# Router front end reworked: logits summed on TensorE and kept in PSUM, per-choice counting, and a five-part one-hot schedule

A Trainium2 kernel in raw Bass, reviewed for correctness before it was run.

## The reference

~~~python
import numpy as np
import jax
import jax.numpy as jnp
def _softmax(x, axis=-1):
    return jax.nn.softmax(x, axis=axis)
def _gelu(x):
    return jax.nn.gelu(x, approximate=True)
def _silu(x):
    return jax.nn.silu(x)
def _sigmoid(x):
    return jax.nn.sigmoid(x)
def _layernorm(x, axis=-1, eps=1e-05):
    m = jnp.mean(x, axis=axis, keepdims=True)
    v = jnp.var(x, axis=axis, keepdims=True)
    return (x - m) / jnp.sqrt(v + eps)
def _scatter_add(tgt, idx, src, axis=0):
    return tgt.at[idx].add(src)
def _segment_sum(src, seg, n):
    return jax.ops.segment_sum(src, seg, n)
kernel_name = 'mk_adaln_ffn_d1_seqx_r2_fff9f0'
def setup_inputs(seed: int=0):
    np.random.seed(seed)
    _w = jnp.asarray
    def _rec_inputs():
        import jax
        import jax.numpy as jnp
        _rk = jax.random.key(seed)
        x = -0.0003929 + 0.9999 * jax.random.normal(jax.random.fold_in(_rk, 1), (4, 1024, 512), jnp.float32)
        _lenS = 1024 - jax.random.randint(jax.random.fold_in(_rk, 7), (4,), 0, max(1, 1024 // 4) + 1, jnp.int32)
        _lenS2 = 1024 - jax.random.randint(jax.random.fold_in(_rk, 8), (4,), 0, max(1, 1024 // 4) + 1, jnp.int32)
        cond_256 = -0.0209273 + 1.04763 * jax.random.normal(jax.random.fold_in(_rk, 11), (4, 128), jnp.float32)
        return (x, cond_256)
    x, cond_256 = _rec_inputs()
    def _L0_cond_setup():
        import jax, jax.numpy as jnp
        import numpy as np
        EPS = 1e-08
        def hamilton(q1, q2):
            w1, x1, y1, z1 = (q1[..., i, :] for i in range(4))
            w2, x2, y2, z2 = (q2[..., i, :] for i in range(4))
            w = w1 * w2 - x1 * x2 - y1 * y2 - z1 * z2
            x = w1 * x2 + x1 * w2 + y1 * z2 - z1 * y2
            y = w1 * y2 - x1 * z2 + y1 * w2 + z1 * x2
            z = w1 * z2 + x1 * y2 - y1 * x2 + z1 * w2
            return jnp.stack([w, x, y, z], axis=-2)
        def _normalize(q):
            return q / jnp.sqrt(jnp.sum(q * q, axis=0, keepdims=True) + EPS)
        key = jax.random.key(seed)
        k1, k2, k3, k4 = jax.random.split(key, 4)
        B, T, d_model = (4, 2048, 512)
        quat_dim = d_model // 4
        x = jax.random.normal(k1, (B, T, d_model), dtype=jnp.float32)
        q_left = jax.random.normal(k2, (4, quat_dim), dtype=jnp.float32)
        q_right = jax.random.normal(k3, (4, quat_dim), dtype=jnp.float32)
        spectral_gate = jax.random.uniform(k4, (1, 1, 1, quat_dim), dtype=jnp.float32)
        return {'x': x, 'q_left': q_left, 'q_right': q_right, 'spectral_gate': spectral_gate}
    _L0_cond_all = _L0_cond_setup()
    _L0_cond_in = {k: v for k, v in _L0_cond_all.items() if k in ('q_right', 'spectral_gate')}
    del _L0_cond_all
    def _L0_ffn_setup():
        import jax, jax.numpy as jnp
        import numpy as np
        E = 8
        K = 2
        D = 512
        H = 2048
        CAP_FACTOR = 1.0
        key = jax.random.key(seed)
        ks = jax.random.split(key, 5)
        x = jax.random.normal(ks[0], (4, 1024, D), jnp.float32)
        gate_w = jax.random.normal(ks[1], (E, D), jnp.float32) * 0.02
        fc1_w = jax.random.normal(ks[2], (E, H, D), jnp.float32) * 0.02
        fc1_b = jnp.zeros((E, 1, H), jnp.float32)
        fc2_w = jax.random.normal(ks[3], (E, H, D), jnp.float32) * 0.02
        fc2_b = jnp.zeros((E, 1, D), jnp.float32)
        return {'x': x, 'gate_w': gate_w, 'fc1_w': fc1_w, 'fc1_b': fc1_b, 'fc2_w': fc2_w, 'fc2_b': fc2_b}
    _L0_ffn_all = _L0_ffn_setup()
    _L0_ffn_in = {k: v for k, v in _L0_ffn_all.items() if k in ('gate_w', 'fc1_w', 'fc1_b', 'fc2_w', 'fc2_b')}
    del _L0_ffn_all
    return {'x': x, 'cond_256': cond_256, 'L0_cond_q_right': _L0_cond_in['q_right'], 'L0_cond_spectral_gate': _L0_cond_in['spectral_gate'], 'L0_ffn_gate_w': _L0_ffn_in['gate_w'], 'L0_ffn_fc1_w': _L0_ffn_in['fc1_w'], 'L0_ffn_fc1_b': _L0_ffn_in['fc1_b'], 'L0_ffn_fc2_w': _L0_ffn_in['fc2_w'], 'L0_ffn_fc2_b': _L0_ffn_in['fc2_b']}
def reference(x, cond_256, L0_cond_q_right, L0_cond_spectral_gate, L0_ffn_gate_w, L0_ffn_fc1_w, L0_ffn_fc1_b, L0_ffn_fc2_w, L0_ffn_fc2_b):
    import jax
    import jax.numpy as jnp
    def _L0_cond_ref(x, q_left, q_right, spectral_gate):
        import jax, jax.numpy as jnp
        import numpy as np
        EPS = 1e-08
        def hamilton(q1, q2):
            w1, x1, y1, z1 = (q1[..., i, :] for i in range(4))
            w2, x2, y2, z2 = (q2[..., i, :] for i in range(4))
            w = w1 * w2 - x1 * x2 - y1 * y2 - z1 * z2
            x = w1 * x2 + x1 * w2 + y1 * z2 - z1 * y2
            y = w1 * y2 - x1 * z2 + y1 * w2 + z1 * x2
            z = w1 * z2 + x1 * y2 - y1 * x2 + z1 * w2
            return jnp.stack([w, x, y, z], axis=-2)
        def _normalize(q):
            return q / jnp.sqrt(jnp.sum(q * q, axis=0, keepdims=True) + EPS)
        B, T, d_model = x.shape
        quat_dim = d_model // 4
        x_quat = x.reshape(B, T, 4, quat_dim)
        x_spectral = jnp.fft.fft(x_quat, axis=1)
        x_filtered = jnp.fft.ifft(x_spectral * spectral_gate, axis=1).real.astype(x.dtype)
        q_left_n = _normalize(q_left)
        q_right_n = _normalize(q_right)
        conj_sign = jnp.array([1.0, -1.0, -1.0, -1.0], dtype=x.dtype)[:, None]
        q_right_conj = q_right_n * conj_sign
        x_right = hamilton(x_filtered, q_right_conj)
        x_rotated = hamilton(q_left_n, x_right)
        return x_rotated.reshape(B, T, d_model)
    def _L0_ffn_ref(x, gate_w, fc1_w, fc1_b, fc2_w, fc2_b):
        import jax, jax.numpy as jnp
        import numpy as np
        E = 8
        K = 2
        D = 512
        H = 2048
        CAP_FACTOR = 1.0
        B, S, Dm = x.shape
        xf = x.reshape(-1, Dm)
        N = xf.shape[0]
        cap = int(K * CAP_FACTOR * ((N + E - 1) // E))
        logits = xf @ gate_w.T
        scores = jax.nn.softmax(logits, axis=-1)
        topv, topi = jax.lax.top_k(scores, K)
        gates = topv / jnp.sum(topv, axis=-1, keepdims=True)
        offset = jnp.zeros((E,), jnp.int32)
        locs = []
        for j in range(K):
            mask = jax.nn.one_hot(topi[:, j], E, dtype=jnp.int32)
            loc_in = jnp.cumsum(mask, axis=0) - 1 + offset[None, :]
            locs.append(jnp.take_along_axis(loc_in, topi[:, j:j + 1], axis=1)[:, 0])
            offset = offset + mask.sum(axis=0)
        loc = jnp.stack(locs, axis=1)
        valid = loc < cap
        flat_idx = jnp.where(valid, topi * cap + loc, 0)
        w = valid.astype(xf.dtype)
        disp = jnp.zeros((E * cap, Dm), xf.dtype)
        disp = disp.at[flat_idx.reshape(-1)].add((xf[:, None, :] * w[:, :, None]).reshape(-1, Dm))
        de = disp.reshape(E, cap, Dm)
        h = jax.nn.relu(jnp.einsum('ecd,ehd->ech', de, fc1_w) + fc1_b)
        eo = jnp.einsum('ech,ehd->ecd', h, fc2_w) + fc2_b
        gathered = eo.reshape(E * cap, Dm)[flat_idx]
        out = jnp.sum(gathered * (gates * w)[:, :, None], axis=1)
        return out.reshape(B, S, Dm)
    x = x + _L0_ffn_ref(_L0_cond_ref(x, cond_256, L0_cond_q_right, L0_cond_spectral_gate), L0_ffn_gate_w, L0_ffn_fc1_w, L0_ffn_fc1_b, L0_ffn_fc2_w, L0_ffn_fc2_b)
    return x
_drawn_inputs = setup_inputs
def setup_inputs(seed=0):
    import zlib
    import numpy as np
    out = dict(_drawn_inputs(seed))
    spreads = {'L0_ffn_fc1_b': (0.0, 0.1), 'L0_ffn_fc2_b': (0.0, 0.1)}
    factors = {}
    for name, (base, spread) in spreads.items():
        noise = np.random.default_rng([zlib.crc32(name.encode()), seed]).standard_normal(out[name].shape)
        drawn = base * np.exp(spread * noise) if base else spread * noise
        out[name] = jnp.asarray(drawn.astype(out[name].dtype))
    for name, factor in factors.items():
        out[name] = (out[name] * factor).astype(out[name].dtype)
    return out
~~~

## The kernel before

This version passed the check below.

Parts that the change does not touch are left out, as marked.

~~~python
from contextlib import ExitStack
import concourse.bass as bass
from concourse import mybir
F32 = mybir.dt.float32
F32R = mybir.dt.float32r
I32 = mybir.dt.int32
BF16 = mybir.dt.bfloat16
ACT = mybir.ActivationFunctionType
ALU = mybir.AluOpType
X = mybir.AxisListType.X
ds = bass.ds
P = 128
def program(nc, x, cond, q_right, spectral, gate_w, fc1_w, fc1_b, fc2_w, fc2_b, out):
    B, S, D = x.shape
    E, H, _ = fc1_w.shape
    TOKENS = B * S
    TOPK = 2
    CAP = TOPK * (TOKENS // E)
    Q = D // P
    TJ = TOKENS // P
    HT = H // P
    SLAB = 512
    SB = SLAB // P
    BLOCKS = E * CAP // P
    GROUPS = HT // 2
    STEPS = 2 * HT
    UNIT = SLAB // 2
    XC = 4
    CHUNKS = TJ // XC
    XBUF = 4
    LAG = 3
    UNITS = CHUNKS * Q
    JH = TJ // 2
    BLK = 32
    W1_DMAS = P // BLK
    SKIP = 2 * TOKENS
    APART = 16
    A22, A11, A12, S1, S2, S3, S4 = range(7)
    B11, B21, T2, T3, T1, T4, B22 = range(7)
    FIRST_ORDER = (B11, B21, T2, T1, T3, T4, B22)
    NEXT_ORDER = (B11, T1, T2, B21, T3, T4, B22)
    BANK_C11, BANK_P5 = 1, 2
    EO = (4, 0)
    ROWS1 = 12
    KEPT = 3
    PHASE2 = (13, 14, 15, 12) + tuple(range(12))
    VERSIONS = STEPS - KEPT
# ... lines 48 to 54 left out
    slots_dram = nc.dram_tensor("slots_dram", [2, 2, P, D], F32, kind="Internal").ap()
    gates_dram = nc.dram_tensor("gates_dram", [TOKENS * E, 1], F32, kind="Internal").ap()
    ctx = ExitStack()
    with ctx:
        def sb(name, shape, dt=F32, where=ctx):
            return where.enter_context(nc.sbuf_tensor(name, shape, dt))
        def sem(name):
            return ctx.enter_context(nc.semaphore(name))
# ... lines 63 to 92 left out
        qn = sb("qn", [P, 2, Q], where=early)
        sign = sb("sign", [P, 2, Q, Q], where=early)
        spread = sb("spread", [P, 2, Q, Q], where=early)
        factor = sb("factor", [P, 2, Q, Q], where=early)
        rot_terms = sb("rot_terms", [P, Q, Q, Q], where=early)
        gwT = sb("gwT", [P, Q, E], where=early)
        grot = sb("grot", [P, Q, E], where=early)
        grot_terms = sb("grot_terms", [P, Q, E, Q], where=early)
        grot_hl = sb("grot_hl", [P, Q, 2 * E], F32R, where=early)
        lg = sb("lg", [P, TJ, E], where=early)
        j1 = sb("j1", [P, TJ], BF16, where=early)
        part_i = sb("part_i", [P, 1], I32, where=early)
        part_f = sb("part_f", [P, 1], where=early)
        first_i = sb("first_i", [P, E], I32, where=early)
        first_f = sb("first_f", [P, E], where=early)
        spaced = sb("spaced", [P, BLOCKS, 2], BF16, where=early)
        ones = sb("ones", [P, P], where=early)
        before = sb("before", [P, P], where=early)
        carry = sb("carry", [P, TOPK * E, TJ], where=early)
        dl = sb("dl", [P, TJ, E], where=early)
        ex = sb("ex", [P, TJ, E], where=early)
# ... lines 114 to 150 left out
        diag = rows[:, 0:2, :].rearrange("p b (k n) -> p (b k) n", n=P)
        x_upper = x_turned[:, :, :, :].rearrange("p b q n -> p (b q n)").rearrange("p (u j n) -> p u j n", u=2, j=Q)
        slab_rows = (rows[:, :, :], h1[:, ROWS1:ROWS1 + SB, :])
        ps = ctx.enter_context(nc.psum_tensor("ps", [P, 8, SLAB], F32))
        eo = ps[:, 0:Q, :]
        hp = ps[:, 4:6, :]
        wp_all = ps[:, 6, :]
        xp_all = ps[:, 7, :]
        xth = ps[:, :, :].rearrange("p a (b n) -> p (a b) n", b=2)
        logits_hl = xp_all.rearrange("p (j a e) -> p j a e", a=2, e=E)
        ahead_ps = hp[:, 0, 0:TOPK * E]
        token_ps = hp[:, 0, 0:2 * BLOCKS].rearrange("p (a q) -> p a q", a=2)
        small_ps = wp_all[:, 0:9]
        gw_ps = wp_all[:, 16:16 + Q * E]
        b1_ps = wp_all[:, P:P + E * HT]
        small_in, gw_in, b1_in = sem("small_in"), sem("gw_in"), sem("b1_in")
        x_in0 = [sem(f"x_in0_{q}") for q in range(Q)]
        x_in = [x_in0] + [[sem(f"x_in{c}_{n}") for n in range(2 if c == 1 else 1)] for c in range(1, CHUNKS)]
        x0_in = [sem(f"x0_in{b}") for b in range(2 * SB)]
        out_init = sem("out_init")
        w1_in = [sem(f"w1_in{t}") for t in range(2)]
# ... lines 172 to 212 left out
        def last_step(v):
            e, n = v // VERSIONS, v % VERSIONS
            return e * STEPS + (n if n < HT - KEPT else n + KEPT)
        def load_cut(eng, to, rows_128, arrived):
            cut = rows_128.rearrange("(hq r) (k dq c) -> dq r k hq c", r=BLK, k=Q, c=BLK)
            for dq in range(W1_DMAS):
                part = to[dq * BLK:(dq + 1) * BLK, :].rearrange("r (k hq c) -> r k hq c", k=Q, c=BLK)
                eng.dma_start(part, cut[dq]).then_inc(arrived, 16)
        def await_step(eng, N):
            if N % HT == HT - 1:
# ... lines 223 to 227 left out
        def _(sp):
            sp.dma_start(small[0:Q, :], cond).then_inc(small_in, 16)
            sp.dma_start(small[Q:2 * Q, :], q_right).then_inc(small_in, 16)
            sp.dma_start(small[2 * Q:2 * Q + 1, :], spectral.rearrange("a b c d -> (a b c) d")).then_inc(small_in, 16)
            sp.dma_start(gw_nat[:, :], gate_w).then_inc(gw_in, 16)
            for q in range(Q):
                sp.dma_start(x_all[:, 0:XC, q * P:(q + 1) * P], x_tiles[:, 0:XC, q * P:(q + 1) * P]).then_inc(x_in0[q], 16)
            for n in range(2):
                half = slice(n * D // 2, (n + 1) * D // 2)
                sp.dma_start(x_all[:, XC:2 * XC, half], x_tiles[:, XC:2 * XC, half]).then_inc(x_in[1][n], 16)
            for c in range(2, CHUNKS):
                tiles = slice(XC * c, XC * (c + 1))
                sp.dma_start(x_all[:, tiles, :], x_tiles[:, tiles, :]).then_inc(x_in[c][0], 16)
            sp.dma_start(b1_nat[:, :], fc1_b.rearrange("e a (t p) -> (e a t) p", p=P)).then_inc(b1_in, 16)
            def load_w1(G):
                for t in range(2):
                    if G:
                        sp.wait_ge(w1_T, 2 * (G - 1) + t + 1)
                    row = (2 * G + t) * P
                    load_cut(sp, w1_raw[:, t, :], w1_rows[row:row + P, :], w1_in[t])
            def load_w2(v):
                if v >= 3:
                    sp.wait_ge(w2_ready, v - 2)
                e, n = v // VERSIONS, v % VERSIONS
                row = (e * HT + (n if n < HT else PHASE2[n - HT + KEPT])) * P
                sp.dma_start(w2_raw[:, v % 3, :], w2_rows[row:row + P, :]).then_inc(w2_in[v % 3], 16)
            def cut_x(V):
                sp.wait_ge(cut_out[V % 2], 16 * (V // 2 + 1))
                for bb in range(2):
                    load_cut(sp, x_blk[:, V % 2 * 2 + bb, :], slots_dram[V % 2, bb], cut_in[V % 2])
            load_w1(0)
            for v in range(3):
                load_w2(v)
            for c in range(CHUNKS):
                tiles = slice(XC * c, XC * (c + 1))
                for arrived in x_in[c]:
                    sp.wait_ge(arrived, 16)
                sp.dma_start(out_tiles[:, tiles, :], x_all[:, tiles, :]).then_inc(out_init, 16)
            load_w1(1)
            load_w1(2)
            cut_x(0)
            cut_x(1)
            for e in range(E):
                last = e == E - 1
                for g in range(GROUPS):
                    G, N = e * GROUPS + g, e * STEPS + 2 * g
                    if not last and g == (2 if e else 4):
                        cut_x(4 * e + 3)
                    if e < E - 2 and g == (5 if e else 6):
                        cut_x(4 * e + 4)
                    if e < E - 2 and g == (6 if e else 7):
# ... lines 279 to 285 left out
                for tile in range(HT):
                    N = e * STEPS + HT + tile
# ... lines 288 to 292 left out
        def _(pool):
            chain = [0]
            def link(ins):
                chain[0] += 1
                ins.then_inc(pool_chain, 1)
                pool.wait_ge(pool_chain, chain[0])
            link(pool.memset(ident[:, :], 0.0))
            pool.affine_select(out=ident[:, :], in_=ident[:, :], compare_op=ALU.not_equal, fill=1.0, base=0,
                               pattern=[[-1, P]], channel_multiplier=1).then_inc(consts_ready, 1)
            link(pool.memset(sign[:, :, :, :], 1.0))
            NEGATIVE = (((0, 1), (0, 2), (0, 3), (1, 2), (2, 3), (3, 1)), ((1, 0), (1, 2), (2, 0), (2, 3), (3, 0), (3, 1)))
            for a in range(2):
                for i, j in NEGATIVE[a]:
                    ins = pool.memset(sign[:, a, i, j:j + 1], -1.0)
            ins.then_inc(signs_ready, 1)
            pool.iota(part_i[:, :], pattern=[[0, 1]], base=0, channel_multiplier=1)
            pool.iota(j1[:, :], pattern=[[1, TJ]], base=1, channel_multiplier=0, allow_small_or_imprecise_dtypes=True)
            pool.iota(first_i[:, :], pattern=[[-1, E]], base=E, channel_multiplier=0)
            pool.iota(expert_i[:, :], pattern=[[1, E], [0, BLOCKS // E]], base=0, channel_multiplier=0).then_inc(consts_ready, 1)
            pool.iota(spaced[:, :, :], pattern=[[APART, E], [1, BLOCKS // E], [0, 2]], base=0, channel_multiplier=0,
                      allow_small_or_imprecise_dtypes=True)
            pool.iota(value[:, :, :], pattern=[[1, P], [0, 2]], base=1, channel_multiplier=0,
                      allow_small_or_imprecise_dtypes=True)
            link(pool.memset(ones[:, :], 1.0))
            link(pool.memset(carry[:, :, :], 1.0))
            pool.memset(carry[:, :, 0:1], 0.0)
            pool.affine_select(out=before[:, :], in_=ones[:, :], compare_op=ALU.is_gt, fill=0.0, base=0,
                               pattern=[[1, P]], channel_multiplier=-1).then_inc(consts_ready, 1)
            mx, v2 = st[:, 0, :], st[:, 3, :]
            pool.wait_ge(masked, 1)
            pool.tensor_tensor(dl[:, :, :], score[:, :, :], mx.unsqueeze(2).to_broadcast([P, TJ, E]), ALU.subtract
                               ).then_inc(shifted, 1)
            pool.wait_ge(exps_ready, 1)
            link(pool.tensor_tensor(ex_sums[:, :, 0:4], ex[:, :, 0:4], ex[:, :, 4:8], ALU.add))
            link(pool.tensor_tensor(ex_sums[:, :, 4:6], ex_sums[:, :, 0:2], ex_sums[:, :, 2:4], ALU.add))
            pool.wait_ge(counts_ready, 1)
            pool.tensor_tensor(gate_parts[:, 0, :], v2, mx, ALU.subtract).then_inc(shifted, 1)
            link(pool.tensor_tensor(gate_parts[:, 2, :], ex_sums[:, :, 4], ex_sums[:, :, 5], ALU.add))
            pool.tensor_scalar(gate_parts[:, 2, :], gate_parts[:, 2, :], 1.0, None, ALU.add).then_inc(sums_made, 1)
            pool.indirect_dma_start(
                rows[:, SB - 1, :], None, x_rows,
                bass.IndirectOffsetOnAxis(ap=part_i[:, 0:1], axis=0)).then_inc(idle_in, 16)
            pool.wait_ge(idle_in, 16)
            pool.wait_ge(slots_ready, 1)
            for b in range(2 * SB):
                pool.indirect_dma_start(
                    x0_rows[:, b, :], None, x_rows,
                    bass.IndirectOffsetOnAxis(ap=gather_row[:, b:b + 1], axis=0)).then_inc(x0_in[b], 16)
            pool.wait_ge(tables_ready, 1)
            def make_gates():
# ... lines 343 to 348 left out
                link(ins)
                pool.tensor_tensor(gm[:, :, :], gm[:, :, :], wt[:, :, :], ALU.add).then_inc(gates_ready, 1)
                pool.wait_ge(gates_ready, 1)
                pool.dma_start(gates_dram.rearrange("(p j e) a -> p j (e a)", j=TJ, e=E), gm[:, :, :]).then_inc(gates_stored, 16)
            def gather_x(V):
# ... lines 354 to 356 left out
                for bb in range(2):
                    at = (V + 4) * 2 + bb
                    pool.indirect_dma_start(
                        to[:, bb, :], None, x_rows,
                        bass.IndirectOffsetOnAxis(ap=gather_row[:, at:at + 1], axis=0)).then_inc(blk_in[bb], 16)
            def store_x(V):
                to = x_blk[:, V % 2 * 2:V % 2 * 2 + 2, :]
# ... lines 364 to 369 left out
            def gather_gates(e):
                if e:
                    pool.wait_ge(gates_in, 16 * 2 * SB * e)
                for at in range(2 * SB * e, 2 * SB * (e + 1)):
                    pool.indirect_dma_start(
                        gates[:, at:at + 1], None, gates_dram,
                        bass.IndirectOffsetOnAxis(ap=gate_row[:, at:at + 1], axis=0)).then_inc(gates_in, 16)
            def gather_rows(s):
                for b in range(SB):
                    at = SB * s + b
                    pool.indirect_dma_start(
                        slab_rows[s % 2][:, b, :], None, out_rows,
                        bass.IndirectOffsetOnAxis(ap=gather_row[:, at:at + 1], axis=0)).then_inc(rows_in, 16)
            def scatter_rows(s):
                for b in range(SB):
                    at = SB * s + b
                    pool.wait_ge(sums_ready, at + 1)
                    pool.indirect_dma_start(
                        out_rows, bass.IndirectOffsetOnAxis(ap=scatter_row[:, at:at + 1], axis=0),
                        slab_rows[s % 2][:, b, :], None, bounds_check=TOKENS - 1, oob_is_err=False).then_inc(rows_out, 16)
                pool.wait_ge(rows_out, 16 * SB * (s + 1))
            def load_b2(e):
# ... lines 392 to 426 left out
        def _(act):
            act.wait_ge(squares_ready, 1)
            act.activation(nrm[:, 2:4], nrm[:, 0:2], ACT.Sqrt).then_inc(norms_ready, 1)
            def w1_high_parts(G, part):
                act.wait_ge(w1_T, 2 * (G + 1))
                if part == 0:
                    act.activation(w1c_hi[:, G, 0:3, :], w1t[:, 1:4, :], ACT.Copy).then_inc(w1a_hi_ready, 1)
                else:
                    act.wait_ge(w1_sums, 4 * (G + 1))
                    act.activation(w1c_hi[:, G, 3:7, :], w1t[:, 4:8, :], ACT.Copy).then_inc(w1_hi_ready, 1)
            def keep_logits(g):
                act.wait_ge(xT_used, Q * (g + 1))
                if g >= 2:
                    act.wait_ge(logits_T, g - 1)
                act.activation(logitsT[:, g % 2, :], hp[0:2 * E, g % 2, :], ACT.Copy).then_inc(logitsT_kept, 1)
            for u in range(UNITS):
                act.wait_ge(xT_ps, u + 1)
                if u >= XBUF:
                    act.wait_ge(xT_used, u - XBUF + 1)
                act.activation(xT_hi[:, u % XBUF, :], eo[:, u % Q, :], ACT.Copy).then_inc(xT_hi_ready, 1)
                if u % Q == Q - 1 and u >= Q:
                    keep_logits(u // Q - 1)
            keep_logits(CHUNKS - 1)
            w1_high_parts(0, 0)
            w1_high_parts(0, 1)
            act.wait_ge(consts_ready, 1)
            act.wait_ge(grot_ready, 1)
            for k in range(2 * Q):
                ins = act.activation(diag[:, k, :], ident[:, :], ACT.Copy, scale=rot[:, k // Q, k % Q:k % Q + 1])
            ins.then_inc(diag_ready, 1)
            act.wait_ge(shifted, 1)
            act.activation(ex[:, :, :], dl[:, :, :], ACT.Exp).then_inc(exps_ready, 1)
            act.wait_ge(b1_T, 1)
            act.activation(b1T[:, :], b1_ps, ACT.Copy).then_inc(b1_kept, 1)
            act.wait_ge(consts_ready, 2)
            act.wait_ge(part_ready, 1)
            for c in range(2 * TOPK):
                k, pairs = c // 2, slice(c % 2 * JH // 2, (c % 2 + 1) * JH // 2)
                act.wait_ge(hot_t_ready, c + 1)
                act.activation(hot_q[:, k, pairs, 1, :, :], hot_t[:, c % 2, :, :, :], ACT.Copy, scale=part_f[:, :]
                               ).then_inc(hots_p_ready, 1)
            act.wait_ge(shifted, 2)
            act.activation(gate_parts[:, 1, :], gate_parts[:, 0, :], ACT.Exp).then_inc(exps_ready, 1)
            def w1_high(G):
                act.wait_ge(w1_sums, 4 * (G + 1))
                if G >= 2:
                    act.wait_ge(p3_done, G - 1)
                act.activation(w1c_hi[:, G % 2, :, :], w1t[:, 1:8, :], ACT.Copy).then_inc(w1_hi_ready, 1)
            def w2_high(N):
                v = version(N)
                act.wait_ge(w2_in[v % 3], 16 * (v // 3 + 1))
                if v >= 3:
                    await_step(act, last_step(v - 3))
                act.activation(w2_hi[:, v % 3, :], w2_raw[:, v % 3, :], ACT.Copy).then_inc(w2_hi_ready, 1)
            def y_high(e, slot, made, src):
                act.wait_ge(rotated, rotated_by(e, 1, 3 if e else 6))
                if made:
                    act.wait_ge(yt_done, 4 * e + made)
                if e:
                    act.wait_ge(p3_done, GROUPS * e)
                act.activation(yc_hi[:, slot, :, :], src, ACT.Copy).then_inc(yc_hi_ready, 1)
            y11, y12 = yfull[:, 0:2, 0:SLAB], yfull[:, 0:2, SLAB:2 * SLAB]
            y21, y22 = yfull[:, 2:4, 0:SLAB], yfull[:, 2:4, SLAB:2 * SLAB]
            def first_term(src, to, parts=range(Q)):
                for i in parts:
                    act.activation(to(i), src, ACT.Copy, scale=rot[:, i, 0:1]).then_inc(y0_done, 1)
            def first_of_slab(e, t, parts):
                act.wait_ge(cut_T, 8 * (e - 1) + 4 * (t + 1))
# ... lines 495 to 516 left out
            def seed_eo(s, b):
                act.wait_ge(b2_in, 16 * (s // 2 + 1))
                act.activation(ps[:, EO[s % 2] + b, :], b2_bc[:, :], ACT.Copy).then_inc(eo_seeded, 1)
            act.wait_ge(slots_ready, 1)
            act.wait_ge(out_init, 16 * CHUNKS)
            w1_high_parts(1, 0)
            for u in range(4):
# ... lines 524 to 526 left out
                else:
                    act.activation(x_upper[:, u - 2, :, :].rearrange("p j n -> p (j n)"),
                                   ps[:, 2 * u:2 * u + 2, :].rearrange("p b n -> p (b n)"), ACT.Copy).then_inc(x_kept, 1)
                    act.wait_ge(x_kept, u - 1)
                    first_term(x_upper[:, u - 2, 0, :], lambda i: yfull[:, i, u * UNIT:(u + 1) * UNIT], (2, 3))
                if u == 0:
                    w1_high_parts(1, 1)
            act.wait_ge(rotated, rotated_by(0, 0, 6))
            act.activation(yc_hi[:, B11, :, :], y11, ACT.Copy).then_inc(yc_hi_ready, 1)
            act.activation(yc_hi[:, B21, :, :], y21, ACT.Copy).then_inc(yc_hi_ready, 1)
            seed_c11(0)
            y_high(0, T2, 2, y11)
            y_high(0, T1, 1, t1)
            y_high(0, T3, 3, y12)
            for e in range(E):
                last = e == E - 1
                for g in range(GROUPS):
                    G, N = e * GROUPS + g, e * STEPS + 2 * g
# ... lines 545 to 550 left out
                    if G:
                        act.wait_ge(c12_done, G)
                    act.activation(s2[:, :], running(G), ACT.Copy).then_inc(s2_ready, 1)
                    if G == 0:
                        y_high(0, T4, 4, y21)
# ... lines 556 to 566 left out
                    if G:
                        act.wait_ge(h_ready, N - (HT if g == 0 else 0))
                    act.activation(s3[:, :], running(G), ACT.Copy).then_inc(s3_ready, 1)
                    if G == 0:
                        keep_c11(N)
# ... lines 572 to 598 left out
                for tile in range(HT):
                    N = e * STEPS + HT + tile
# ... lines 601 to 630 left out
        def _(dve):
# ... lines 632 to 640 left out
            link(dve.tensor_reduce(nrm[:, 0:2], sq[:, :, :], X, ALU.add))
            dve.tensor_scalar(nrm[:, 0:2], nrm[:, 0:2], 1e-8, None, ALU.add).then_inc(squares_ready, 1)
            dve.wait_ge(norms_ready, 1)
            link(dve.reciprocal(nrm[:, 0:2], nrm[:, 2:4]))
# ... lines 645 to 647 left out
            MOVES = ((0, slice(0, 4), slice(0, 4)), (1, slice(0, 4, 2), slice(1, 4, 2)), (1, slice(1, 4, 2), slice(0, 4, 2)),
# ... lines 649 to 676 left out
            def sum_w1(G, n):
                if n == 0:
                    dve.wait_ge(w1_T, 2 * (G + 1))
                    dve.tensor_tensor(w1t[:, 4, :], w1t[:, 0, :], w1t[:, 1, :], ALU.add).then_inc(w1_sums, 1)
                    dve.tensor_tensor(w1t[:, 6, :], w1t[:, 2, :], w1t[:, 0, :], ALU.subtract).then_inc(w1_sums, 1)
                if n == 1:
                    dve.wait_ge(w1_sums, 4 * G + 1)
                    dve.tensor_tensor(w1t[:, 5, :], w1t[:, 4, :], w1t[:, 2, :], ALU.subtract).then_inc(w1_sums, 1)
                if n == 2:
                    dve.wait_ge(w1_sums, 4 * G + 3)
                    dve.tensor_tensor(w1t[:, 7, :], w1t[:, 3, :], w1t[:, 5, :], ALU.subtract).then_inc(w1_sums, 1)
            def w1_low_parts(G, part):
                if part == 0:
                    dve.wait_ge(w1a_hi_ready, G + 1)
# ... lines 691 to 697 left out
            for u in range(UNITS):
# ... lines 699 to 701 left out
                if u == 2 * Q:
                    dve.wait_ge(consts_ready, 2)
                    dve.tensor_copy(part_f[:, :], part_i[:, :]).then_inc(part_ready, 1)
                    dve.tensor_copy(first_f[:, :], first_i[:, :])
                    link(dve.tensor_copy(expert_f[:, :], expert_i[:, :]))
                if u in (20, 22):
                    turn_w1(0, (u // 2 - 10,))
                if u in (24, 26, 28):
                    sum_w1(0, u // 2 - 12)
            def per_e(ap):
                return ap.unsqueeze(2).to_broadcast([P, TJ, E])
            mx, v2, w1m, w2m = st[:, 0, :], st[:, 3, :], st[:, 4, :], st[:, 5, :]
            hot3 = hot[:, :, :, :].rearrange("p k e j -> p (k e) j")
            dve.wait_ge(logits_T, CHUNKS)
            link(dve.tensor_reduce(lg[:, :, :], logits_hl.rearrange("p j a e -> p j e a"), X, ALU.add))
            first_bc = first_f[:, :].unsqueeze(1).to_broadcast([P, TJ, E])
            for k, (v, w, from_) in enumerate(((mx, w1m, lg[:, :, :]), (v2, w2m, score[:, :, :]))):
                hot_k = hot[:, k, :, :].rearrange("p e j -> p j e")
                link(dve.reduce_max(v, from_, X))
                link(dve.tensor_tensor(wt[:, :, :], from_, per_e(v), ALU.is_equal))
                link(dve.tensor_tensor(wt[:, :, :], wt[:, :, :], first_bc, ALU.mult))
                link(dve.reduce_max(w, wt[:, :, :], X))
                link(dve.tensor_tensor(hot_k, wt[:, :, :], per_e(w), ALU.is_equal))
                if k == 0:
                    dve.scalar_tensor_tensor(score[:, :, :], hot_k, -1e30, lg[:, :, :], ALU.mult, ALU.add).then_inc(masked, 1)
                    dve.wait_ge(masked, 1)
            dve.wait_ge(consts_ready, 3)
            dve.tensor_tensor_scan(cnt[:, :, :].rearrange("p k j -> p (k j)"),
                                   carry[:, :, :].rearrange("p k j -> p (k j)"),
                                   hot[:, :, :, :].rearrange("p k e j -> p (k e j)"), 0.0, ALU.mult, ALU.add
                                   ).then_inc(counts_ready, 1)
            dve.tensor_scalar(base_kj[:, :, :], st[:, 4:6, :], -float(APART), float(E * APART), ALU.mult, ALU.add)
            dve.wait_ge(ahead_ready, 1)
            link(dve.tensor_tensor(cnt[:, :, :], cnt[:, :, :], ahead_ps.unsqueeze(2).to_broadcast([P, TOPK * E, TJ]), ALU.add))
            link(dve.tensor_tensor(loc[:, :, :], cnt[:, :, :], hot3, ALU.mult))
            link(dve.reduce_sum(place[:, :, :], loc[:, :, :].rearrange("p (k e) j -> p k j e", k=TOPK), X))
            link(dve.tensor_scalar(slot_t[:, :, :], place[:, :, :], -0.5 * (P + 1), 1.0 / P, ALU.add, ALU.mult))
            link(dve.tensor_scalar(block_f[:, :, :], slot_t[:, :, :], float(3 << 22), -float(3 << 22), ALU.add, ALU.add))
            dve.scalar_tensor_tensor(q_f[:, :, :], block_f[:, :, :], float(CAP // P), base_kj[:, :, :], ALU.min, ALU.add)
            link(dve.scalar_tensor_tensor(b_f[:, :, :], block_f[:, :, :], -float(P), place[:, :, :], ALU.mult, ALU.add))
            def of_pairs(ap, width):
                return ap.rearrange("p (m t) -> p m t", t=2).unsqueeze(2).to_broadcast([P, JH // 2, width, 2])
            for c in range(2 * TOPK):
                k, js = c // 2, slice(c % 2 * JH, (c % 2 + 1) * JH)
                pairs = slice(c % 2 * JH // 2, (c % 2 + 1) * JH // 2)
                numbers = value[:, :, :].unsqueeze(1).to_broadcast([P, JH // 2, P, 2])
                if c >= 2:
                    dve.wait_ge(hots_p_ready, c - 1)
                    dve.wait_ge(hots_ready, c - 1)
                blocks = spaced[:, :, :].unsqueeze(1).to_broadcast([P, JH // 2, BLOCKS, 2])
                dve.tensor_tensor(hot_t[:, c % 2, :, :, :], blocks, of_pairs(q_f[:, k, js], BLOCKS),
                                  ALU.is_equal).then_inc(hot_t_ready, 1)
                dve.tensor_tensor(hot_b[:, k, pairs, :, :], numbers, of_pairs(b_f[:, k, js], P), ALU.is_equal)
                dve.wait_ge(hot_t_ready, c + 1)
                dve.tensor_tensor(hot_q[:, k, pairs, 0, :, :], hot_t[:, c % 2, :, :, :], of_pairs(j1[:, js], BLOCKS),
                                  ALU.mult).then_inc(hots_ready, 1)
            w1_low_parts(0, 0)
            dve.wait_ge(hots_used, 2 * TOPK)
            link(dve.tensor_copy(j_part[:, :], token_ps[:, 0, :]))
            link(dve.scalar_tensor_tensor(token1[:, :], token_ps[:, 1, :], float(TJ), j_part[:, :], ALU.mult, ALU.add))
            dve.tensor_scalar(gather_row[:, :], token1[:, :], -1.0, 0.0, ALU.add, ALU.max).then_inc(slots_ready, 1)
            dve.tensor_scalar(gate_f[:, :], token1[:, :], -1.0, 0.0, ALU.add, ALU.max)
            link(dve.tensor_scalar(skip[:, :], token1[:, :], 0.0, float(SKIP), ALU.is_equal, ALU.mult))
            dve.scalar_tensor_tensor(gate_row[:, :], gate_f[:, :], float(E), expert_f[:, :], ALU.mult, ALU.add)
            dve.scalar_tensor_tensor(scatter_row[:, :], token1[:, :], -1.0, skip[:, :], ALU.add, ALU.add
                                     ).then_inc(tables_ready, 1)
            e2, total, s1, s2_, both = (gate_parts[:, n, :] for n in range(1, 6))
# ... lines 769 to 848 left out
            def low_of(N, full):
                dve.wait_ge(h_hi_ready, N + 1)
                dve.scalar_tensor_tensor(h_lo[:, N % 3, :], full, 0.0, h_hi[:, N % 3, :].bitcast(F32), ALU.max, ALU.subtract
                                         ).then_inc(h_ready, 1)
            def add_rows(s, blocks):
                dve.wait_ge(rows_in, 16 * SB * (s + 1))
                dve.wait_ge(gates_in, 16 * 2 * SB * (s // 2 + 1))
                for b in blocks:
                    at = SB * s + b
                    to = slab_rows[s % 2][:, b, :]
                    dve.wait_ge(eo_done, at + 1)
                    dve.scalar_tensor_tensor(to, ps[:, EO[s % 2] + b, :], gates[:, at:at + 1], to, ALU.mult, ALU.add
                                             ).then_inc(sums_ready, 1)
            turn_w1(1)
            sum_w1(1, 0)
            sum_w1(1, 1)
            sum_w1(1, 2)
            rotate_ps(0)
            w1_low_parts(1, 0)
            rotate_ps(1)
            rotate_half(2)
            y_low(0, B11, y11)
            y_low(0, B21, y21)
            rotate_half(3)
            for n in range(3):
                y_sum(0, n)
            y_low(0, T2, y11)
            y_low(0, T1, t1)
# ... lines 877 to 881 left out
            def keep_c22(G, bias):
                dve.wait_ge(p5_done, G + 1)
                dve.wait_ge(s3_ready, G + 1)
                dve.scalar_tensor_tensor(h1[:, 2 * (G % GROUPS) + 1, :], ps[:, BANK_P5, :], bias, s3[:, :],
                                         ALU.add, ALU.add).then_inc(c22_done, 1)
            def keep_c12(G, bias):
                dve.wait_ge(p3_done, G + 1)
                dve.wait_ge(s2_ready, G + 1)
                dve.scalar_tensor_tensor(h1[:, 2 * (G % GROUPS), :], ps[:, BANK_P5, :], bias, s2[:, :],
                                         ALU.add, ALU.add).then_inc(c12_done, 1)
            def low_of_c21(N):
                dve.wait_ge(h_hi_ready, N + 1)
# ... lines 894 to 910 left out
            for e in range(E):
                last = e == E - 1
                for g in range(GROUPS):
                    G, N = e * GROUPS + g, e * STEPS + 2 * g
# ... lines 915 to 954 left out
                for tile in range(HT):
                    N = e * STEPS + HT + tile
# ... lines 957 to 991 left out
        def _(pe):
            pe.wait_ge(consts_ready, 1)
            pe.wait_ge(small_in, 48)
            pe.wait_ge(gw_in, 16)
# ... lines 996 to 1003 left out
            def take_logits(u):
                bank = hp[0:2 * E, (u // Q) % 2, :]
                q = u % Q
                pe.wait_ge(xT_ready, u + 1)
                if q == 0 and u >= 2 * Q:
                    pe.wait_ge(logitsT_kept, u // Q - 1)
                pe.matmul(bank, grot_hl[:, q, :], xT_hi[:, u % XBUF, :], start=(q == 0), stop=False)
                pe.matmul(bank, grot_hl[:, q, :], xT_lo[:, u % XBUF, :], start=False, stop=(q == Q - 1)).then_inc(xT_used, 1)
            def turn_logits(g):
                pe.wait_ge(logitsT_kept, g + 1)
                for t in range(XC):
                    at = (g * XC + t) * 2 * E
                    ins = pe.transpose(xp_all[:, at:at + 2 * E], logitsT[:, g % 2, t * P:(t + 1) * P],
                                       ident[0:2 * E, 0:2 * E])
                ins.then_inc(logits_T, 1)
            for u in range(UNITS + LAG):
                if u < UNITS:
                    if u < Q:
                        pe.wait_ge(x_in0[u], 16)
                    elif u % Q == 0:
                        pe.wait_ge(x_in[u // Q][0], 16)
                    elif u == Q + Q // 2:
                        pe.wait_ge(x_in[1][1], 16)
                    for t in range(XC):
                        ins = pe.transpose(eo[:, u % Q, t * P:(t + 1) * P],
                                           x_all[:, (u // Q) * XC + t, (u % Q) * P:(u % Q + 1) * P], ident[:, :])
# ... lines 1030 to 1034 left out
                if u >= LAG:
                    take_logits(u - LAG)
                if u % Q == 1 and u >= 2 * Q:
                    turn_logits(u // Q - 2)
            turn_logits(CHUNKS - 1)
            pe.wait_ge(b1_in, 16)
            pe.transpose(b1_ps, b1_nat[:, :], ident[:, :]).then_inc(b1_T, 1)
            pe.wait_ge(consts_ready, 3)
            pe.wait_ge(counts_ready, 1)
            pe.matmul(ahead_ps, before[:, :], cnt[:, :, TJ - 1], start=True, stop=False)
            pe.matmul(ahead_ps[:, E:2 * E], ones[:, :], cnt[:, 0:E, TJ - 1], start=False, stop=True).then_inc(ahead_ready, 1)
            def idle(count):
                for n in range(count):
                    pe.matmul(ps[:, 7, :], w1c_hi[:, 0, A11, 0:P], w1c_hi[:, 0, S1:S3, :], start=True, stop=True)
            pe.wait_ge(w1_hi_ready, 1)
            pe.wait_ge(shifted, 1)
            idle(12)
            for c in range(2 * TOPK):
                pe.wait_ge(hots_ready, c + 1)
                pe.wait_ge(hots_p_ready, c + 1)
                for j in range(c % 2 * JH, (c % 2 + 1) * JH):
                    ins = pe.matmul(token_ps, hot_b[:, c // 2, j // 2, :, j % 2], hot_q[:, c // 2, j // 2, :, :, j % 2],
                                    start=(c == 0 and j == 0), stop=(c == 2 * TOPK - 1 and j == TJ - 1))
                ins.then_inc(hots_used, 1)
            idle(11)
            for b in range(2 * SB):
                if 0 < b < 2 * SB - 2:
                    idle(3)
                pe.wait_ge(x0_in[b], 16)
                for j in range(Q):
                    ins = pe.transpose(xth[:, 4 * (b // 2) + j, b % 2 * P:(b % 2 + 1) * P], x0_rows[:, b, j * P:(j + 1) * P], ident[:, :])
                ins.then_inc(x_T, 1)
            pe.wait_ge(diag_ready, 1)
# ... lines 1068 to 1172 left out
            for e in range(E):
                p1(e * GROUPS)
                p1(e * GROUPS + 1)
                for g in range(GROUPS):
                    G, N = e * GROUPS + g, e * STEPS + 2 * g
# ... lines 1178 to 1218 left out
_INS = ['x', 'cond_256', 'L0_cond_q_right', 'L0_cond_spectral_gate', 'L0_ffn_gate_w', 'L0_ffn_fc1_w',
        'L0_ffn_fc1_b', 'L0_ffn_fc2_w', 'L0_ffn_fc2_b']
def kernel(**inputs):
# ... lines 1222 to 1227 left out
    for name in _INS:
        a = _np.ascontiguousarray(inputs[name])
        arrays[f"in_{name}"] = a
        args.append(nc.dram_tensor(f"in_{name}", a.shape, _mybir.dt.from_np(a.dtype), kind="ExternalInput").ap())
    shape = tuple(inputs["x"].shape)
    args.append(nc.dram_tensor("out_0", shape, _mybir.dt.float32, kind="ExternalOutput").ap())
# ... lines 1234 to 1237 left out
~~~

## The change

The change shortens the serial chain that turns logits into token slots. TensorE now adds the high and low logit parts with a small stacked-identity matmul, so VectorE reads finished logits straight from PSUM and the `lg` reduction disappears. Counting and prefix offsets run per choice, so first-choice work on TensorE overlaps second-choice selection on VectorE. The one-hot tables are cut into five parts with a short tail, and a w1 load is held back behind the first token gathers.

~~~diff
--- before.py
+++ after.py
@@ -30,8 +30,9 @@
     XBUF = 4
     LAG = 3
     UNITS = CHUNKS * Q
     JH = TJ // 2
+    PARTS = ((0, 0, JH), (0, JH, TJ), (1, 0, JH), (1, JH, TJ - JH // 2), (1, TJ - JH // 2, TJ))
     BLK = 32
     W1_DMAS = P // BLK
     SKIP = 2 * TOKENS
     APART = 16
@@ -98,9 +99,9 @@
         gwT = sb("gwT", [P, Q, E], where=early)
         grot = sb("grot", [P, Q, E], where=early)
         grot_terms = sb("grot_terms", [P, Q, E, Q], where=early)
         grot_hl = sb("grot_hl", [P, Q, 2 * E], F32R, where=early)
-        lg = sb("lg", [P, TJ, E], where=early)
+        both_parts = sb("both_parts", [2 * E, E], where=early)
         j1 = sb("j1", [P, TJ], BF16, where=early)
         part_i = sb("part_i", [P, 1], I32, where=early)
         part_f = sb("part_f", [P, 1], where=early)
         first_i = sb("first_i", [P, E], I32, where=early)
@@ -156,10 +157,10 @@
         hp = ps[:, 4:6, :]
         wp_all = ps[:, 6, :]
         xp_all = ps[:, 7, :]
         xth = ps[:, :, :].rearrange("p a (b n) -> p (a b) n", b=2)
-        logits_hl = xp_all.rearrange("p (j a e) -> p j a e", a=2, e=E)
-        ahead_ps = hp[:, 0, 0:TOPK * E]
+        logits_ps = xp_all[:, 0:TJ * E].rearrange("p (j e) -> p j e", e=E)
+        ahead_ps = [hp[:, k, 0:E] for k in range(TOPK)]
         token_ps = hp[:, 0, 0:2 * BLOCKS].rearrange("p (a q) -> p a q", a=2)
         small_ps = wp_all[:, 0:9]
         gw_ps = wp_all[:, 16:16 + Q * E]
         b1_ps = wp_all[:, P:P + E * HT]
@@ -263,8 +264,10 @@
                 for arrived in x_in[c]:
                     sp.wait_ge(arrived, 16)
                 sp.dma_start(out_tiles[:, tiles, :], x_all[:, tiles, :]).then_inc(out_init, 16)
             load_w1(1)
+            for arrived in x0_in:
+                sp.wait_ge(arrived, 16)
             load_w1(2)
             cut_x(0)
             cut_x(1)
             for e in range(E):
@@ -298,8 +301,10 @@
                 pool.wait_ge(pool_chain, chain[0])
             link(pool.memset(ident[:, :], 0.0))
             pool.affine_select(out=ident[:, :], in_=ident[:, :], compare_op=ALU.not_equal, fill=1.0, base=0,
                                pattern=[[-1, P]], channel_multiplier=1).then_inc(consts_ready, 1)
+            pool.wait_ge(consts_ready, 1)
+            pool.tensor_tensor(both_parts[:, :], ident[0:2 * E, 0:E], ident[0:2 * E, E:2 * E], ALU.add)
             link(pool.memset(sign[:, :, :, :], 1.0))
             NEGATIVE = (((0, 1), (0, 2), (0, 3), (1, 2), (2, 3), (3, 1)), ((1, 0), (1, 2), (2, 0), (2, 3), (3, 0), (3, 1)))
             for a in range(2):
                 for i, j in NEGATIVE[a]:
@@ -324,9 +329,9 @@
                                ).then_inc(shifted, 1)
             pool.wait_ge(exps_ready, 1)
             link(pool.tensor_tensor(ex_sums[:, :, 0:4], ex[:, :, 0:4], ex[:, :, 4:8], ALU.add))
             link(pool.tensor_tensor(ex_sums[:, :, 4:6], ex_sums[:, :, 0:2], ex_sums[:, :, 2:4], ALU.add))
-            pool.wait_ge(counts_ready, 1)
+            pool.wait_ge(counts_ready, 2)
             pool.tensor_tensor(gate_parts[:, 0, :], v2, mx, ALU.subtract).then_inc(shifted, 1)
             link(pool.tensor_tensor(gate_parts[:, 2, :], ex_sums[:, :, 4], ex_sums[:, :, 5], ALU.add))
             pool.tensor_scalar(gate_parts[:, 2, :], gate_parts[:, 2, :], 1.0, None, ALU.add).then_inc(sums_made, 1)
             pool.indirect_dma_start(
@@ -459,12 +464,12 @@
             act.wait_ge(b1_T, 1)
             act.activation(b1T[:, :], b1_ps, ACT.Copy).then_inc(b1_kept, 1)
             act.wait_ge(consts_ready, 2)
             act.wait_ge(part_ready, 1)
-            for c in range(2 * TOPK):
-                k, pairs = c // 2, slice(c % 2 * JH // 2, (c % 2 + 1) * JH // 2)
+            for c, (k, begin, end) in enumerate(PARTS):
                 act.wait_ge(hot_t_ready, c + 1)
-                act.activation(hot_q[:, k, pairs, 1, :, :], hot_t[:, c % 2, :, :, :], ACT.Copy, scale=part_f[:, :]
+                act.activation(hot_q[:, k, begin // 2:end // 2, 1, :, :], hot_t[:, c % 2, 0:(end - begin) // 2, :, :], ACT.Copy,
+                               scale=part_f[:, :]
                                ).then_inc(hots_p_ready, 1)
             act.wait_ge(shifted, 2)
             act.activation(gate_parts[:, 1, :], gate_parts[:, 0, :], ACT.Exp).then_inc(exps_ready, 1)
             def w1_high(G):
@@ -710,54 +715,54 @@
                     sum_w1(0, u // 2 - 12)
             def per_e(ap):
                 return ap.unsqueeze(2).to_broadcast([P, TJ, E])
             mx, v2, w1m, w2m = st[:, 0, :], st[:, 3, :], st[:, 4, :], st[:, 5, :]
-            hot3 = hot[:, :, :, :].rearrange("p k e j -> p (k e) j")
             dve.wait_ge(logits_T, CHUNKS)
-            link(dve.tensor_reduce(lg[:, :, :], logits_hl.rearrange("p j a e -> p j e a"), X, ALU.add))
             first_bc = first_f[:, :].unsqueeze(1).to_broadcast([P, TJ, E])
-            for k, (v, w, from_) in enumerate(((mx, w1m, lg[:, :, :]), (v2, w2m, score[:, :, :]))):
+            for k, (v, w, from_) in enumerate(((mx, w1m, logits_ps), (v2, w2m, score[:, :, :]))):
                 hot_k = hot[:, k, :, :].rearrange("p e j -> p j e")
                 link(dve.reduce_max(v, from_, X))
                 link(dve.tensor_tensor(wt[:, :, :], from_, per_e(v), ALU.is_equal))
                 link(dve.tensor_tensor(wt[:, :, :], wt[:, :, :], first_bc, ALU.mult))
                 link(dve.reduce_max(w, wt[:, :, :], X))
                 link(dve.tensor_tensor(hot_k, wt[:, :, :], per_e(w), ALU.is_equal))
                 if k == 0:
-                    dve.scalar_tensor_tensor(score[:, :, :], hot_k, -1e30, lg[:, :, :], ALU.mult, ALU.add).then_inc(masked, 1)
+                    dve.scalar_tensor_tensor(score[:, :, :], hot_k, -1e30, logits_ps, ALU.mult, ALU.add).then_inc(masked, 1)
                     dve.wait_ge(masked, 1)
-            dve.wait_ge(consts_ready, 3)
-            dve.tensor_tensor_scan(cnt[:, :, :].rearrange("p k j -> p (k j)"),
-                                   carry[:, :, :].rearrange("p k j -> p (k j)"),
-                                   hot[:, :, :, :].rearrange("p k e j -> p (k e j)"), 0.0, ALU.mult, ALU.add
-                                   ).then_inc(counts_ready, 1)
+                    dve.wait_ge(consts_ready, 3)
+                dve.tensor_tensor_scan(cnt[:, k * E:(k + 1) * E, :].rearrange("p e j -> p (e j)"),
+                                       carry[:, k * E:(k + 1) * E, :].rearrange("p e j -> p (e j)"),
+                                       hot[:, k, :, :].rearrange("p e j -> p (e j)"), 0.0, ALU.mult, ALU.add
+                                       ).then_inc(counts_ready, 1)
             dve.tensor_scalar(base_kj[:, :, :], st[:, 4:6, :], -float(APART), float(E * APART), ALU.mult, ALU.add)
-            dve.wait_ge(ahead_ready, 1)
-            link(dve.tensor_tensor(cnt[:, :, :], cnt[:, :, :], ahead_ps.unsqueeze(2).to_broadcast([P, TOPK * E, TJ]), ALU.add))
-            link(dve.tensor_tensor(loc[:, :, :], cnt[:, :, :], hot3, ALU.mult))
+            for k in range(TOPK):
+                of_k = slice(k * E, (k + 1) * E)
+                dve.wait_ge(ahead_ready, k + 1)
+                link(dve.tensor_tensor(cnt[:, of_k, :], cnt[:, of_k, :], ahead_ps[k].unsqueeze(2).to_broadcast([P, E, TJ]), ALU.add))
+                ins = dve.tensor_tensor(loc[:, of_k, :], cnt[:, of_k, :], hot[:, k, :, :], ALU.mult)
+            link(ins)
             link(dve.reduce_sum(place[:, :, :], loc[:, :, :].rearrange("p (k e) j -> p k j e", k=TOPK), X))
             link(dve.tensor_scalar(slot_t[:, :, :], place[:, :, :], -0.5 * (P + 1), 1.0 / P, ALU.add, ALU.mult))
             link(dve.tensor_scalar(block_f[:, :, :], slot_t[:, :, :], float(3 << 22), -float(3 << 22), ALU.add, ALU.add))
             dve.scalar_tensor_tensor(q_f[:, :, :], block_f[:, :, :], float(CAP // P), base_kj[:, :, :], ALU.min, ALU.add)
             link(dve.scalar_tensor_tensor(b_f[:, :, :], block_f[:, :, :], -float(P), place[:, :, :], ALU.mult, ALU.add))
-            def of_pairs(ap, width):
-                return ap.rearrange("p (m t) -> p m t", t=2).unsqueeze(2).to_broadcast([P, JH // 2, width, 2])
-            for c in range(2 * TOPK):
-                k, js = c // 2, slice(c % 2 * JH, (c % 2 + 1) * JH)
-                pairs = slice(c % 2 * JH // 2, (c % 2 + 1) * JH // 2)
-                numbers = value[:, :, :].unsqueeze(1).to_broadcast([P, JH // 2, P, 2])
+            for c, (k, begin, end) in enumerate(PARTS):
+                js, pairs, m = slice(begin, end), slice(begin // 2, end // 2), (end - begin) // 2
+                def of_pairs(ap, width):
+                    return ap.rearrange("p (m t) -> p m t", t=2).unsqueeze(2).to_broadcast([P, m, width, 2])
+                numbers = value[:, :, :].unsqueeze(1).to_broadcast([P, m, P, 2])
+                blocks = spaced[:, :, :].unsqueeze(1).to_broadcast([P, m, BLOCKS, 2])
+                table = hot_t[:, c % 2, 0:m, :, :]
                 if c >= 2:
                     dve.wait_ge(hots_p_ready, c - 1)
                     dve.wait_ge(hots_ready, c - 1)
-                blocks = spaced[:, :, :].unsqueeze(1).to_broadcast([P, JH // 2, BLOCKS, 2])
-                dve.tensor_tensor(hot_t[:, c % 2, :, :, :], blocks, of_pairs(q_f[:, k, js], BLOCKS),
-                                  ALU.is_equal).then_inc(hot_t_ready, 1)
+                dve.tensor_tensor(table, blocks, of_pairs(q_f[:, k, js], BLOCKS), ALU.is_equal).then_inc(hot_t_ready, 1)
                 dve.tensor_tensor(hot_b[:, k, pairs, :, :], numbers, of_pairs(b_f[:, k, js], P), ALU.is_equal)
                 dve.wait_ge(hot_t_ready, c + 1)
-                dve.tensor_tensor(hot_q[:, k, pairs, 0, :, :], hot_t[:, c % 2, :, :, :], of_pairs(j1[:, js], BLOCKS),
-                                  ALU.mult).then_inc(hots_ready, 1)
+                dve.tensor_tensor(hot_q[:, k, pairs, 0, :, :], table, of_pairs(j1[:, js], BLOCKS), ALU.mult
+                                  ).then_inc(hots_ready, 1)
             w1_low_parts(0, 0)
-            dve.wait_ge(hots_used, 2 * TOPK)
+            dve.wait_ge(hots_used, len(PARTS))
             link(dve.tensor_copy(j_part[:, :], token_ps[:, 0, :]))
             link(dve.scalar_tensor_tensor(token1[:, :], token_ps[:, 1, :], float(TJ), j_part[:, :], ALU.mult, ALU.add))
             dve.tensor_scalar(gather_row[:, :], token1[:, :], -1.0, 0.0, ALU.add, ALU.max).then_inc(slots_ready, 1)
             dve.tensor_scalar(gate_f[:, :], token1[:, :], -1.0, 0.0, ALU.add, ALU.max)
@@ -862,10 +867,10 @@
             turn_w1(1)
             sum_w1(1, 0)
             sum_w1(1, 1)
             sum_w1(1, 2)
+            w1_low_parts(1, 0)
             rotate_ps(0)
-            w1_low_parts(1, 0)
             rotate_ps(1)
             rotate_half(2)
             y_low(0, B11, y11)
             y_low(0, B21, y21)
@@ -1011,11 +1016,11 @@
                 pe.matmul(bank, grot_hl[:, q, :], xT_lo[:, u % XBUF, :], start=False, stop=(q == Q - 1)).then_inc(xT_used, 1)
             def turn_logits(g):
                 pe.wait_ge(logitsT_kept, g + 1)
                 for t in range(XC):
-                    at = (g * XC + t) * 2 * E
-                    ins = pe.transpose(xp_all[:, at:at + 2 * E], logitsT[:, g % 2, t * P:(t + 1) * P],
-                                       ident[0:2 * E, 0:2 * E])
+                    at = (g * XC + t) * E
+                    ins = pe.matmul(xp_all[:, at:at + E], logitsT[:, g % 2, t * P:(t + 1) * P], both_parts[:, :],
+                                    start=True, stop=True)
                 ins.then_inc(logits_T, 1)
             for u in range(UNITS + LAG):
                 if u < UNITS:
                     if u < Q:
@@ -1040,22 +1045,24 @@
             pe.wait_ge(b1_in, 16)
             pe.transpose(b1_ps, b1_nat[:, :], ident[:, :]).then_inc(b1_T, 1)
             pe.wait_ge(consts_ready, 3)
             pe.wait_ge(counts_ready, 1)
-            pe.matmul(ahead_ps, before[:, :], cnt[:, :, TJ - 1], start=True, stop=False)
-            pe.matmul(ahead_ps[:, E:2 * E], ones[:, :], cnt[:, 0:E, TJ - 1], start=False, stop=True).then_inc(ahead_ready, 1)
+            pe.matmul(ahead_ps[0], before[:, :], cnt[:, 0:E, TJ - 1], start=True, stop=True).then_inc(ahead_ready, 1)
+            pe.matmul(ahead_ps[1], ones[:, :], cnt[:, 0:E, TJ - 1], start=True, stop=False)
+            pe.wait_ge(counts_ready, 2)
+            pe.matmul(ahead_ps[1], before[:, :], cnt[:, E:2 * E, TJ - 1], start=False, stop=True).then_inc(ahead_ready, 1)
             def idle(count):
                 for n in range(count):
                     pe.matmul(ps[:, 7, :], w1c_hi[:, 0, A11, 0:P], w1c_hi[:, 0, S1:S3, :], start=True, stop=True)
             pe.wait_ge(w1_hi_ready, 1)
             pe.wait_ge(shifted, 1)
             idle(12)
-            for c in range(2 * TOPK):
+            for c, (k, begin, end) in enumerate(PARTS):
                 pe.wait_ge(hots_ready, c + 1)
                 pe.wait_ge(hots_p_ready, c + 1)
-                for j in range(c % 2 * JH, (c % 2 + 1) * JH):
-                    ins = pe.matmul(token_ps, hot_b[:, c // 2, j // 2, :, j % 2], hot_q[:, c // 2, j // 2, :, :, j % 2],
-                                    start=(c == 0 and j == 0), stop=(c == 2 * TOPK - 1 and j == TJ - 1))
+                for j in range(begin, end):
+                    ins = pe.matmul(token_ps, hot_b[:, k, j // 2, :, j % 2], hot_q[:, k, j // 2, :, :, j % 2],
+                                    start=(c == 0 and j == 0), stop=(c == len(PARTS) - 1 and j == TJ - 1))
                 ins.then_inc(hots_used, 1)
             idle(11)
             for b in range(2 * SB):
                 if 0 < b < 2 * SB - 2:
~~~

## The check

The check is the build for the chip, then a run in the instruction-level simulator with its race detector on. The run must end, and the outputs must be finite and agree with the reference within bounds. The ways it can end:

A. it passes
B. a data race: two accesses to the same memory (SBUF, PSUM or DRAM) that nothing orders, a PSUM bank conflict among them
C. a semaphore race: a wait that different increments can meet, or an increment or clear that is not ordered with a wait and can change what the wait sees
D. deadlock or hang: instructions wait on each other for ever, whether the build finds the cycle, the simulator stops, or the run times out
E. NaN or inf turns up in an output or on the way
F. wrong values: finite, but they differ from the reference by more than the check allows
G. a read of memory that was never written or still holds another tile's data, or an access out of bounds
H. the build refuses the kernel: no space, an operand or instruction that the hardware rules do not allow, or a check of the builder such as low-precision accumulation
I. the chip stops the program with an error

## The review, before the run

Sizes used: TJ = 32, JH = 16, E = 8, CHUNKS = 8. `PARTS` is (0,0,16), (0,16,32), (1,0,16), (1,16,24), (1,24,32).

**`cnt` against the prefix matmuls (least trusted).** TensorE now issues three matmuls:
- M1, `ahead_ps[0]` from `before` and `cnt[:, 0:E, TJ - 1]`, raises `ahead_ready` to 1.
- M2, `ahead_ps[1]` from `ones` and the same `cnt[:, 0:E, TJ - 1]`, carries no increment.
- M3 follows `pe.wait_ge(counts_ready, 2)`, reads `cnt[:, E:2 * E, TJ - 1]` and raises `ahead_ready` to 2.

VectorE at k = 0 does `dve.wait_ge(ahead_ready, k + 1)`, a wait for 1. It then rewrites `cnt[:, of_k, :]` in place, which is `cnt[:, 0:8, :]` including column TJ-1.

The value 1 proves only that M1 finished. M2 still reads those bytes, and its completion is first visible through M3's increment, the value 2. `counts_ready` runs from VectorE to TensorE, so it cannot order M2's read before VectorE's write.

No other TensorE-to-VectorE edge lies between. The old code had one increment, on the last matmul, before any rewrite of `cnt`.

In time, M2 probably runs during the second-choice ops, so values would likely be right. By ordering alone, though, this is an unsynchronised read and write. Waiting for 2 before the first rewrite, or issuing M2 before the matmul that signals, would close it.

**`logits_ps` in bank 7.** It is read in place until the `score` instruction that raises `masked`. The `idle` matmuls overwrite bank 7, but only after `pe.wait_ge(shifted, 1)`. Pool raises `shifted` after waiting for `masked`. Safe.

**`both_parts`.** The Pool add waits for `consts_ready` 1, so `ident` is complete. It has no increment of its own, but the later `signs_ready` on the same engine covers it, as the existing sign memsets already rely on. The rotation and `grot_hl` that TensorE consumes should depend on that signal. `both_parts[p, e]` is 1 at p = e and p = E + e, so the matmul gives high plus low in fp32. Every product is by 0 or 1, so the routing values should hold.

**PSUM groups.** Each logit matmul is start and stop, so clearing the bank's bits loses no partial sum. `ahead_ps[0]` is in bank 4 and `ahead_ps[1]` in bank 5, so VectorE may read one while TensorE writes the other. M2 starts and M3 accumulates in bank 5 with no start between. ScalarE's last read of bank 5 is covered by `logitsT_kept` 8. `token_ps` restarts bank 4 only after `hots_ready` 1, which follows VectorE's reads.

**Operands.** Each VectorE instruction has at most one tensor input in PSUM. Logit columns run to 256, inside one bank.

**Scans.** `carry` is zero at j = 0 for every expert, so splitting by choice changes nothing. The wait for `consts_ready` 3 moves earlier, but Pool raises it before waiting for `masked`. Pool's wait for `counts_ready` 2 covers `v2`.

**Five parts.** `hot_t_ready`, `hots_ready`, `hots_p_ready` and `hots_used` each count 5 over the loops shown. Reuse of `hot_t[c % 2]` waits for both readers of part c-2. Pair slices are 0:8, 8:16, 0:8, 8:12 and 12:16. Token matmul start and stop fall on the first and last of 64.

**Deadlock.** SP waits on all eight `x0_in` before `load_w1(2)`. Those gathers need `slots_ready`, and nothing before that needs the third w1 group. Moving `w1_low_parts(1, 0)` ahead of `rotate_ps(0)` needs only ScalarE's `w1_high_parts(1, 0)`, which comes before its x copies.

**Residual.** Dropping `lg` shifts later `early` tensors against whatever reuses that space. The allocations left out cannot be checked here.

A 9%, B 83%, C 1%, D 2%, E 1%, F 2%, G 1%, H 1%, I 0%.

Forecast: B.

## The result

The version failed with a data race.

~~~text
RaceCondition: Single-core race (core 0)
WRITE(cnt) without proper synchronization with prior op READ(cnt) which is PE instruction #241, but this WRITE is only synchronized with PE instructions through #240.
Prior Instruction I-9067 :  PE Matmult out=[dt.float32@ps_set+2560:[[4096, 128], [1, 8]]] in=[dt.float32@cnt_set+31:[[512, 128], [32, 8]], dt.float32@ones_set:[[128, 128], [1, 128]]] start_tensor_calc=True stop_tensor_calc=False tile_size=(128, 128) tile_position=(0, 0) 
Current Instruction I-5542 : DVE TensorTensor wait:S[ahead_ready]>=1 out=[dt.float32@cnt_set:[[512, 128], [1, 256]]] in=[dt.float32@cnt_set:[[512, 128], [1, 256]], dt.float32@ps_set+2048:[[4096, 128], [1, 8], [0, 32]]] op=AluOpType.add  update:S[dve_chain]++1
~~~

## The repair

A later version passed the same check. Against the failing version:

~~~diff
--- before.py
+++ after.py
@@ -1040,20 +1040,20 @@
                 if u >= LAG:
                     take_logits(u - LAG)
                 if u % Q == 1 and u >= 2 * Q:
                     turn_logits(u // Q - 2)
             turn_logits(CHUNKS - 1)
             pe.wait_ge(b1_in, 16)
             pe.transpose(b1_ps, b1_nat[:, :], ident[:, :]).then_inc(b1_T, 1)
             pe.wait_ge(consts_ready, 3)
             pe.wait_ge(counts_ready, 1)
+            pe.matmul(ahead_ps[1], ones[:, :], cnt[:, 0:E, TJ - 1], start=True, stop=False)
             pe.matmul(ahead_ps[0], before[:, :], cnt[:, 0:E, TJ - 1], start=True, stop=True).then_inc(ahead_ready, 1)
-            pe.matmul(ahead_ps[1], ones[:, :], cnt[:, 0:E, TJ - 1], start=True, stop=False)
             pe.wait_ge(counts_ready, 2)
             pe.matmul(ahead_ps[1], before[:, :], cnt[:, E:2 * E, TJ - 1], start=False, stop=True).then_inc(ahead_ready, 1)
             def idle(count):
                 for n in range(count):
                     pe.matmul(ps[:, 7, :], w1c_hi[:, 0, A11, 0:P], w1c_hi[:, 0, S1:S3, :], start=True, stop=True)
             pe.wait_ge(w1_hi_ready, 1)
             pe.wait_ge(shifted, 1)
             idle(12)
             for c, (k, begin, end) in enumerate(PARTS):
~~~

## Why

The fault is a read of `cnt` that no semaphore value known to the writer covers. After `pe.wait_ge(counts_ready, 1)`, TensorE issues three matmuls. Call them M1, M2 and M3.

- M1: `pe.matmul(ahead_ps[0], before[:, :], cnt[:, 0:E, TJ - 1], start=True, stop=True).then_inc(ahead_ready, 1)`
- M2: `pe.matmul(ahead_ps[1], ones[:, :], cnt[:, 0:E, TJ - 1], start=True, stop=False)`, with no increment
- M3: the accumulating matmul on `cnt[:, E:2 * E, TJ - 1]`, after `pe.wait_ge(counts_ready, 2)`, which raises `ahead_ready` to 2

VectorE's loop `for k in range(TOPK)` waits with `dve.wait_ge(ahead_ready, k + 1)`. On its first trip, k = 0, that is a wait for 1. The next instruction adds `ahead_ps[0]` into `cnt[:, of_k, :]` in place, with `of_k` equal to 0:8. A value of 1 says that M1 is done and says nothing of M2, which stands after it. The first increment that TensorE makes after M2 is M3's, which raises the value to 2.

The tool's addresses match this. The prior read is `cnt_set+31` with step 32 and count 8, which is column TJ-1 = 31 of experts 0 to 7. Its weights are `ones_set` and its output is `ps_set+2560`. Since 2560 = 5 × 512, that is bank 5, which holds `ahead_ps[1]`, so instruction #241 is M2.

The write covers `cnt_set` elements 0 to 255, that is 8 experts × 32 columns, and includes all eight elements M2 reads. Its PSUM input at +2048 is bank 4, which holds `ahead_ps[0]`. It carries `wait:S[ahead_ready]>=1`, which reaches only #240, the signalling M1.

The version before had one increment, on the last matmul that read `cnt`, and rewrote `cnt` once after it. Splitting the signal per choice kept the data dependence: `ahead_ps[0]` is ready at 1. It dropped the anti-dependence, because the second choice's offset also reads the first choice's counts.

The repair moves M2 in front of M1 and changes nothing else. Both TensorE reads of `cnt[:, 0:E, TJ - 1]` now stand at or before the instruction that raises `ahead_ready` to 1. Matmuls complete in program order, so that value covers both.

M3 may still be outstanding when VectorE rewrites 0:8, but it reads entries 8 to 15 of that axis, the second choice's counts. VectorE's rewrite of those waits for 2, which M3 raises.

The bank 5 group also survives the move. M1's `start=True` now falls between M2 and M3, but it targets bank 4, and a start clears the bits of its own bank only. This is a cure: the missing order now exists, at the price of one small matmul before the first signal.

The logits matmul, the five `PARTS`, SP's `x0_in` waits, the split scans and the moved `w1_low_parts(1, 0)` are not touched by the repair. The repaired version passed with all of them in place.

The evidence does not show whether any output of the failing version was wrong. Waiting for `ahead_ready` 2 on the first trip should also remove the race, but gives up the overlap of the first choice's add with M3 (not run).

## On a chip

The missing order is real on a chip as well: the Trainium overview states that the engines run in parallel and synchronise only through semaphores, and by the code nothing holds VectorE's add back until M2 has read. The harm, if the add wins, would be wrong offsets for second choices and so wrong token slots. How often that would happen is not shown; it is most exposed if TensorE reaches M1 late, since VectorE is then already waiting for the value 1 and M2 has only just been issued.

## The review in hindsight

The review was right in letter, buffer and pair of instructions. The deciding step was to number the matmuls and ask which of them the value 1 covers: "The value 1 proves only that M1 finished." It then checked that `counts_ready` runs the other way and that no other TensorE-to-VectorE edge lies between. One of the two cures it offered, "issuing M2 before the matmul that signals", is the repair that passed.

One step is weaker than it reads: "In time, M2 probably runs during the second-choice ops". That assumes TensorE reaches M1 early, but `pe.wait_ge(b1_in, 16)` and a transpose stand before it. If that load is late, VectorE may already be waiting when M1 signals. The forecast did not rest on this step.

## What to carry to other kernels

When one completion signal is split into several so that a consumer can start earlier, list every read of each buffer the consumer then overwrites, not only the results it needs. Matmuls complete in program order, so a value raised by a matmul covers that matmul and the matmuls before it; a matmul issued after the signal is not covered, however small it is. If an in-place update follows the early signal, check that the signalling engine's reads of that slice stand at or before the instruction that raises it, or make the update wait for a later value; that order alone does not cover reads by other engines and by DMAs. When matmuls are reordered to do so, check that no start falls in the bank of a group that is still open.
